# A change to a kernel

A Trainium2 kernel in raw Bass. Each change is traced through the code before it is run; then its result is given, and at the end why.

## The inputs

From the reference program:

~~~python
kernel_name = 'mk_xattn_ffn_d2_seqx_r4_d12f69'
~~~

The reference program's inputs, by name, type and shape:

~~~text
x: float32 [8, 256, 512]
ctx_2048: float32 [8, 256, 512]
L0_xattn_time_decay: float32 [512]
L0_xattn_time_first: float32 [512]
L0_ffn_sw1: float32 [256, 512]
L0_ffn_swg: float32 [256, 512]
L0_ffn_sw2: float32 [512, 256]
L0_ffn_rw1: float32 [16, 256, 128]
L0_ffn_rwg: float32 [16, 256, 128]
L0_ffn_rw2: float32 [16, 128, 256]
L0_ffn_Wg: float32 [16, 512]
L0_ffn_Wdown: float32 [128, 512]
L0_ffn_Wup: float32 [512, 128]
L0_ffn_biases: float32 [16]
L1_xattn_Wh: float32 [4, 128, 128]
L1_xattn_wg_w: float32 [512, 512]
L1_xattn_wo_w: float32 [512, 512]
L1_xattn_gn_gamma: float32 [512]
L1_xattn_gn_beta: float32 [512]
L1_ffn_Wsh_up: float32 [2, 512, 256]
L1_ffn_Wsh_down: float32 [2, 256, 512]
L1_ffn_Wrt_up: float32 [16, 512, 256]
L1_ffn_Wrt_down: float32 [16, 256, 512]
L1_ffn_W_router: float32 [512, 16]
~~~

## The kernel

This version passes the check below. Parts that the changes do not touch are left out, as marked.

~~~python
from contextlib import ExitStack
import concourse.bass as bass
from concourse import mybir
F32 = mybir.dt.float32
F32R = mybir.dt.float32r
BF16 = mybir.dt.bfloat16
I32 = mybir.dt.int32
U32 = mybir.dt.uint32
ALU = mybir.AluOpType
ACT = mybir.ActivationFunctionType
AX_X = mybir.AxisListType.X
P = 128
B, S, D = 8, 256, 512
T = B * S
NT = T // P
GT = 4
GW = GT * P
NG = NT // GT
KD = D // P
LAT, HID, E0 = 128, 256, 16
TOP0 = 8
SCALE0 = 2.5
HJ = HID // P
E1 = 16
SLOTS = 2 * NT + E1 - 1
LN_EPS = 1e-5
NEVER = -1e38
class Ticks:
    def __init__(self, sem, base=0):
        self.sem, self.base, self.n = sem, base, 0
# ... lines 31 to 34 left out
def product(pe, out, w, x, first=True, last=True):
    pe.matmul(out, w[0], x[0], start=first, stop=False)
    pe.matmul(out, w[0], x[1], start=False, stop=False)
    return pe.matmul(out, w[1], x[0], start=False, stop=last)
def whole(ap):
    return ap.bitcast(F32)
class Memory:
    def __init__(self, nc, ctx):
        self.nc, self.ctx, self.sems = nc, ctx, []
    def sb(self, name, shape, dtype=F32):
        return self.ctx.enter_context(self.nc.sbuf_tensor(name, shape, dtype))
    def pair(self, name, shape):
        return self.sb(name + "_hi", shape, F32R), self.sb(name + "_lo", shape, F32R)
    def bank(self, name, dtype=F32):
        return self.ctx.enter_context(self.nc.psum_tensor(name, [P, 512], dtype))
    def sem(self, name):
        self.sems.append(self.ctx.enter_context(self.nc.semaphore(name)))
        return self.sems[-1]
def wait_count(eng, sem, count):
    if not isinstance(count, int) or count > 0:
        eng.wait_ge(sem, count)
# ... lines 56 to 64 left out
def mix_stage(nc, kept, io):
    C_DOWN, C_SGATE, C_SUP, C_ROUTE = 0, LAT, LAT + HID, LAT + 2 * HID
    C_ALL = C_ROUTE + P
# ... lines 68 to 73 left out
    with ExitStack() as ctx:
        mem = Memory(nc, ctx)
        sb, sem = mem.sb, mem.sem
        front = mem.pair("w_front", [P, KD, C_ALL])
        raw = sb("w_raw", [P, 2, C_ROUTE + E0])
        shared_down = mem.pair("w_shared_down", [P, HJ, D])
        bias = sb("gate_bias", [P, E0])
# ... lines 81 to 89 left out
        minus_half = sb("minus_half", [P, GT])
        ctx_t = sb("ctx_t", [P, KD, GW])
        stats = sb("stats", [P, 2, GT, 6])
        meanvar = sb("meanvar", [P, 2, GT, 2])
        vareps = sb("vareps", [P, 2, GT])
        rstd = sb("rstd", [P, 2, GT])
        minus_mean = sb("minus_mean", [P, 2, GT])
        offset = sb("minus_mean_rstd", [P, 2, GT])
        xn = [sb(f"xn_{which}", [P, GT, D]) for which in range(2)]
# ... lines 99 to 107 left out
        logit_t = sb("logit_t", [E0, GW])
# ... lines 109 to 122 left out
        norm_bank = turn_bank + y_bank
# ... lines 124 to 126 left out
        set_dve, set_pool, set_act = sem("set_by_dve"), sem("set_by_pool"), sem("set_by_act")
        stats_ready, meanvar_ready, rstd_ready, vareps_ready, offset_ready, normed, turned = (
            [sem(f"{name}_{which}") for which in range(2)]
            for name in ("stats_ready", "meanvar_ready", "rstd_ready", "vareps_ready", "offset_ready", "normed", "turned"))
# ... lines 131 to 134 left out
        hi_ready, lo_ready = sem("xnt_hi_ready"), sem("xnt_lo_ready")
# ... lines 136 to 152 left out
        def flat(ap):
            return ap.rearrange("p c t -> p (c t)")
# ... lines 155 to 454 left out
        def _(pe):
# ... lines 456 to 510 left out
            def rows(g):
                pe.wait_ge(w_lo_ready, KD + HJ)
                for i in range(GT):
                    if i == 0:
                        pe.wait_ge(read_act, act_read(g, HIDDEN))
                    if i == 1:
                        pe.wait_ge(read_dve, dve_read(g, HIDDEN + 1))
                    if i == 2:
                        pe.wait_ge(read_act, act_read(g, HIDDEN + 2))
                    if i == 3:
                        pe.wait_ge(read_dve, dve_read(g, HIDDEN + 3))
                    for j in range(HJ):
                        if i == 0:
                            pe.wait_ge(hidden_ready, g * HJ + j + 1)
                        done = product(pe, out_bank[(ROWS + i) % 4][:, :],
                                       [h[:, j, i * P:(i + 1) * P] for h in hidp], [w[:, j, :] for w in shared_down],
                                       first=(j == 0), last=(j == HJ - 1))
                    done.then_inc(filled, 1)
# ... lines 529 to 560 left out
    for sem in sems:
        pool.sem_clear(sem)
def latent_moe_stage(nc, kept, io):
    HALVES = NG * HJ
    C_UP, C_GATE, C_DOWN = 0, HID, 2 * HID
    C_ALL = 2 * HID + HJ * LAT
    SPLIT_LAG, DOWN_LAG = 2, 4
    with ExitStack() as ctx:
        mem = Memory(nc, ctx)
        sb, sem = mem.sb, mem.sem
        latp = mem.pair("latent_p", [P, T])
        raw = sb("expert_raw", [P, 2, C_ALL])
# ... lines 573 to 599 left out
        def _(sp):
# ... lines 601 to 609 left out
        def _(pool):
# ... lines 611 to 627 left out
        def _(act):
# ... lines 629 to 668 left out
        def _(dve):
# ... lines 670 to 706 left out
        def _(pe):
# ... lines 708 to 745 left out
class Split:
    def __init__(self, mem, name, parts, raw=None, loaded=None):
        self.parts = parts
        self.raw = raw if raw is not None else mem.sb(name + "_raw", [P, len(parts), max(p[3] for p in parts)])
        self.first_loaded, self.rest_loaded = loaded or (mem.sem(name + "_first_loaded"), mem.sem(name + "_rest_loaded"))
        self.hi_ready, self.lo_ready = mem.sem(name + "_hi_ready"), mem.sem(name + "_lo_ready")
    def raw_part(self, n):
        _, hi, _, width = self.parts[n]
        flat = self.raw[:, n, 0:width]
        return flat.rearrange("p (k e) -> p k e", k=hi.shape[1]) if len(hi.shape) == 3 else flat
    def load(self, eng):
        for n, (src, hi, _, width) in enumerate(self.parts):
            out = self.raw_part(n) if len(src.shape) == 3 and len(hi.shape) == 3 else self.raw[:, n, 0:width]
            eng.dma_start(out, src).then_inc(self.rest_loaded if n else self.first_loaded, 16)
    def on_scalar(self, act, parts):
        for n in parts:
            if n == 0:
                act.wait_ge(self.first_loaded, 16)
            if n == 1:
                act.wait_ge(self.rest_loaded, 16 * (len(self.parts) - 1))
            act.activation(self.parts[n][1], self.raw_part(n), ACT.Copy).then_inc(self.hi_ready, 1)
    def on_pool(self, pool, parts):
        for n in parts:
            _, hi, lo, _ = self.parts[n]
            pool.wait_ge(self.hi_ready, n + 1)
            pool.tensor_tensor(lo, self.raw_part(n), whole(hi), ALU.subtract).then_inc(self.lo_ready, 1)
    def on_vector(self, dve, parts):
        for n in parts:
            _, hi, lo, _ = self.parts[n]
            dve.wait_ge(self.hi_ready, n + 1)
            dve.tensor_tensor(lo, self.raw_part(n), whole(hi), ALU.subtract).then_inc(self.lo_ready, 1)
class Norm:
    def __init__(self, mem, name, eps, passed):
        self.eps, self.passed = eps, passed
        self.stats = mem.sb(name + "_stats", [P, GT, 6])
        self.meanvar = mem.sb(name + "_meanvar", [P, GT, 2])
        self.vareps = mem.sb(name + "_vareps", [P, GT])
        self.rstd = mem.sb(name + "_rstd", [P, GT])
        self.minus_half = mem.sb(name + "_minus_half", [P, GT])
        self.stats_ready, self.meanvar_ready = mem.sem(name + "_stats_ready"), mem.sem(name + "_meanvar_ready")
        self.half_set, self.vareps_ready = mem.sem(name + "_half_set"), mem.sem(name + "_vareps_ready")
        self.rstd_ready, self.normed = mem.sem(name + "_rstd_ready"), mem.sem(name + "_normed")
    def pool_start(self, pool):
        pool.memset(self.minus_half[:, :], -0.5).then_inc(self.half_set, 1)
        pool.wait_ge(self.half_set, 1)
    def on_pool(self, pool, n):
        wait_alone(pool, self.meanvar_ready, n * GT + GT, self.passed)
        pool.tensor_scalar(self.vareps[:, :], self.meanvar[:, :, 1], self.eps, None, ALU.add).then_inc(self.vareps_ready, 1)
        pool.wait_ge(self.vareps_ready, n + 1)
        wait_count(pool, self.normed, n * GT)
        pool.tensor_tensor(self.rstd[:, :], self.vareps[:, :], self.minus_half[:, :], ALU.pow).then_inc(self.rstd_ready, 1)
    def stats_on_vector(self, dve, n, i, row):
        dve.bn_stats(self.stats[:, i, :], row).then_inc(self.stats_ready, 1)
    def meanvar_on_vector(self, dve, n, meanwhile=None):
        for i in range(GT):
            wait_alone(dve, self.stats_ready, n * GT + i + 1, self.passed)
            dve.bn_aggr(self.meanvar[:, i, :], self.stats[:, i, :]).then_inc(self.meanvar_ready, 1)
        if meanwhile is not None:
            meanwhile()
        dve.wait_ge(self.rstd_ready, n + 1)
# ... lines 806 to 811 stand in the diff
        mem = Memory(nc, ctx)
        sb, sem = mem.sb, mem.sem
        w_up, w_head, w_gate = mem.pair("w_up0", [P, D]), mem.pair("w_head", [P, D]), mem.pair("w_ogate", [P, KD, D])
        split = Split(mem, "query_w",
                      [(io["wup_t"], w_up[0][:, :], w_up[1][:, :], D),
                       (io["heads"].rearrange("h p e -> p h e"), w_head[0][:, :], w_head[1][:, :], D)]
                      + [(io["wg"][k * P:(k + 1) * P, :], w_gate[0][:, k], w_gate[1][:, k], D) for k in range(KD)])
        norm = Norm(mem, "query_norm", LN_EPS, kept.passed)
        accp = mem.pair("accp", [P, GW])
        xn = sb("xn2", [P, GT, D])
# ... lines 822 to 826 left out
        row_filled, row_added = sem("row_filled"), sem("row_added")
        turned, hi_ready, lo_ready = sem("turned2"), sem("xn2t_hi"), sem("xn2t_lo")
# ... lines 829 to 833 left out
        def _(pool):
# ... lines 835 to 843 left out
        def _(sp):
# ... lines 845 to 849 left out
        def _(act):
# ... lines 851 to 877 left out
        def _(dve):
# ... lines 879 to 904 left out
        def _(pe):
# ... lines 906 to 945 left out
def attention_stage(nc, kept, io):
    H2 = S // 2
    MASKED = S + H2
    with ExitStack() as ctx:
        mem = Memory(nc, ctx)
        sb, sem = mem.sb, mem.sem
# ... lines 952 to 979 left out
        def _(sp):
# ... lines 981 to 985 left out
        def _(pool):
# ... lines 987 to 999 left out
        def _(act):
# ... lines 1001 to 1051 left out
        def _(dve):
# ... lines 1053 to 1111 left out
        def _(pe):
# ... lines 1113 to 1153 left out
def load_shared(eng, kept, io):
    first, rest = kept.shared_loaded
    eng.dma_start(kept.shared_raw[:, 0, 0:KD * E1].rearrange("p (k e) -> p k e", k=KD),
                  io["w_router"].rearrange("(k p) e -> p k e", p=P)).then_inc(first, 16)
    for k in range(KD):
        eng.dma_start(kept.shared_raw[:, 1 + k, :], io["wsh_up"][k * P:(k + 1) * P, :]).then_inc(rest, 16)
    for j in range(2 * HID // P):
        eng.dma_start(kept.shared_raw[:, 1 + KD + j, :], io["wsh_down"][j * P:(j + 1) * P, :]).then_inc(rest, 16)
def output_stage(nc, kept, io):
    GN_EPS = 1e-3
    with ExitStack() as ctx:
        mem = Memory(nc, ctx)
        sb, sem = mem.sb, mem.sem
# ... lines 1167 to 1172 stand in the diff
        z = sb("z", [P, 2, GW])
# ... lines 1174 to 1177 left out
        turned, y_read, z_ready, z_hi, z_lo = sem("turned4"), sem("y_read"), sem("z_ready"), sem("z_hi"), sem("z_lo")
        row_filled, row_added = sem("row4_filled"), sem("row4_added")
# ... lines 1180 to 1183 left out
        def _(pool):
            norm.pool_start(pool)
            norm.on_pool(pool, 0)
            split.on_pool(pool, range(len(split.parts)))
# ... lines 1188 to 1197 stand in the diff
            split.on_scalar(act, range(len(split.parts)))
            act.wait_ge(small_loaded, 16)
            def scaled(g, c):
                n = g * KD + c
                act.wait_ge(turned, n + 1)
                wait_count(act, z_ready, n - 1)
                act.activation(yt[:, c % 2], turn_bank[c][:, :], ACT.Identity, scale=gamma_beta[:, 0, c:c + 1],
                               bias=gamma_beta[:, 1, c:c + 1]).then_inc(y_read, 1)
            def hi_part(g, slot, c):
# ... lines 1207 to 1209 left out
                act.activation(zp[slot][0][:, c], z[:, c % 2], ACT.Copy).then_inc(z_hi, 1)
            def gated(g, slot):
# ... lines 1212 to 1214 left out
                    hi_part(g, slot, c - 1)
# ... lines 1216 to 1221 stand in the diff
                for i in range(GT):
                    norm.stats_on_vector(dve, g, i, out_row(g, i))
                norm.meanvar_on_vector(dve, g, meanwhile)
                wait_count(dve, turned, g * KD)
# ... lines 1226 to 1232 left out
            def lo_part(g, slot, c):
                dve.wait_ge(z_hi, g * KD + c + 1)
                dve.tensor_tensor(zp[slot][1][:, c], z[:, c % 2], whole(zp[slot][0][:, c]), ALU.subtract).then_inc(z_lo, 1)
            def norms_and_gated(g, slot):
                if g + 1 < NG:
                    norms(g + 1, meanwhile=lambda: gate(g, 0))
                else:
                    gate(g, 0)
                for c in range(1, KD):
# ... lines 1242 to 1258 stand in the diff
                for c in range(KD):
                    wait_count(pe, y_read, (g - 1) * KD + c + 1)
                    for i in range(GT):
                        if c == 0:
                            pe.wait_ge(norm.normed, g * GT + i + 1)
                        done = pe.transpose(turn_bank[c][:, i * P:(i + 1) * P], yn[:, i, c * P:(c + 1) * P], kept.ident[:, :])
                    done.then_inc(turned, 1)
            def rows(g):
                pe.wait_ge(split.lo_ready, KD)
                for i in range(GT):
                    wait_count(pe, row_added, g * GT - GT + i + 1)
                    for k in range(KD):
                        if i == 0:
                            pe.wait_ge(z_lo, g * KD + k + 1)
                        done = product(pe, row_bank[i][:, :], [x[:, k, i * P:(i + 1) * P] for x in zp[g % 2]],
                                       [w[:, k] for w in w_out], first=(k == 0), last=(k == KD - 1))
                    done.then_inc(row_filled, 1)
# ... lines 1276 to 1280 left out
def route_stage(nc, kept, io):
    NH = 2 * HID // P
    CU, CD = KD * HID, HJ * D
    RING, SETS, BEFORE, LAST = 4, 4, 2, NG - 1
    with ExitStack() as ctx:
        mem = Memory(nc, ctx)
# ... lines 1287 to 1293 stand in the diff
        top8, index8 = sb("top8_5", [P, NT, 8]), sb("index8", [P, NT, 8], U32)
        route_gate, route_row = sb("route_gate", [P, 2, NT]), sb("route_row", [P, 2, NT], I32)
        slot_token, slot_expert, slot_place = (sb(n, [P, SLOTS], I32) for n in ("slot_token", "slot_expert", "slot_place"))
        slot_limit = sb("slot_limit", [P, E1], I32)
        expert_no, slot_no, lane_no = sb("expert_no", [P, E1]), sb("slot_no", [P, SLOTS]), sb("lane_no", [P, P])
        tile_ends, tile_no, row_no = sb("tile_ends", [P, NT + 1]), sb("tile_no", [P, NT]), sb("row_no", [P, 1])
# ... lines 1300 to 1350 stand in the diff
        member_ready, counted, ids_hot, ids_filled = sem("member_ready"), sem("counted"), sem("ids_hot"), sem("ids_filled")
# ... lines 1352 to 1364 left out
        def flat(ap):
            return ap.rearrange("p a b -> p (a b)")
        def turned_x(part, g, cols):
            if g < BEFORE:
                return xnt_early[g][part][:, :, cols]
# ... lines 1370 to 1382 stand in the diff
                    sp.wait_ge(logit_filled, g + 1)
                    sp.wait_ge(up_filled, (g + 1) * NH)
                if e == RING:
                    sp.wait_ge(planned, 1)
                if e >= RING:
                    last = sp.value_load(slot_limit[0:1, e - RING:e - RING + 1], min_val=1, max_val=SLOTS)
                    sp.wait_ge(y_ready, last)
# ... lines 1390 to 1396 left out
                sp.dma_start(out[:, j, :], kept.x[:, j, :]).then_inc(out_stored, 16)
# ... lines 1398 to 1418 stand in the diff
                    (tile_no[:, :], [[1, NT]], 0, 0), (row_no[:, :], [[1, 1]], 0, 1)):
# ... lines 1420 to 1422 left out
            pool.memset(all_ones[:, :], 1.0).then_inc(set_pool, 1)
            pool.wait_ge(set_pool, 1)
            pool.memset(keep[:, :, 0:1], 0.0)
# ... lines 1426 to 1436 stand in the diff
                pool.indirect_dma_start(rows[:, s % 2, :], None, kept.xn_dram,
# ... lines 1438 to 1444 left out
            for stored in row_stored[0] + row_stored[1]:
                pool.wait_ge(stored, 16 * NG // 2)
# ... lines 1447 to 1449 left out
            pool.wait_ge(y_stored[0], 16 * ((SLOTS + 1) // 2))
            pool.wait_ge(y_stored[1], 16 * (SLOTS // 2))
            for j in range(NT):
                fetch_back(j)
# ... lines 1454 to 1479 stand in the diff
                wait_count(act, hid_lo, n - 1)
                act.activation(hid[:, j % 2], up_bank[j % 2][:, :], ACT.Gelu).then_inc(gelu_ready, 1)
                act.wait_ge(gelu_ready, n + 1)
                if j == 0:
                    wait_count(act, row_filled, g * GT)
                act.activation(hidp[0][:, j], hid[:, j % 2], ACT.Copy).then_inc(hid_hi, 1)
# ... lines 1486 to 1493 left out
            def up_weights(s, i):
# ... lines 1495 to 1498 left out
                act.activation(w_slot[i], w_ring[:, bass.ds(place, 1), 0:CU].rearrange("p o m -> p (o m)"), ACT.Copy
                               ).then_inc(w_copied, 1)
            def hidden_and_store(s, i, more=True):
                if more:
# ... lines 1503 to 1535 stand in the diff
            hidden_and_store(1, 1)
            with act.Fori(1, SLOTS // 2) as pair:
                s = 2 * pair
                hidden_and_store(s, 0)
# ... lines 1540 to 1556 stand in the diff
                    dve.tensor_tensor(turned_x(1, g, tile_cols(i)), by_chunk(norm_bank[i][:, :]),
                                      whole(turned_x(0, g, tile_cols(i))), ALU.subtract).then_inc(lo_ready, 1)
            def split_hidden(g, chunks):
                for j in chunks:
                    dve.wait_ge(hid_hi, g * NH + j + 1)
                    dve.tensor_tensor(hidp[1][:, j], hid[:, j % 2], whole(hidp[0][:, j]), ALU.subtract).then_inc(hid_lo, 1)
            def add_rows(g, tiles):
                for i in tiles:
                    row = kept.x[:, g * GT + i, :]
                    dve.wait_ge(row_filled, g * GT + i + 1)
                    dve.tensor_tensor(row, row, row_bank[i % 2][:, :], ALU.add).then_inc(row_added, 1)
# ... lines 1568 to 1570 left out
            def along(ap, n, axis):
                shape = list(ap.shape)
# ... lines 1573 to 1579 stand in the diff
                    dve.wait_ge(plan, last - (g + 1) * GT + 1 + j)
                    found = step.tick(dve.max_index(index8[:, j], top8[:, j], logits[:, j]))
                return found
            def shift():
                peak = top8[:, :, 0]
                dve.tensor_tensor(route_gate[:, :, :], top8[:, :, 0:2].rearrange("p j c -> p c j"), along(peak, 2, 1),
                                  ALU.subtract).then_inc(shifted, 1)
                dve.tensor_tensor(logits[:, :, :], logits[:, :, :], along(peak, E1, 2), ALU.subtract).then_inc(shifted, 1)
            def weigh():
                dve.wait_ge(exped, 2)
                on(dve.tensor_reduce(total_exp[:, :], probs[:, :, :], AX_X, ALU.add))
                on(dve.reciprocal(total_exp[:, :], total_exp[:, :]))
                on(dve.tensor_tensor(route_gate[:, :, :], route_gate[:, :, :], along(total_exp[:, :], 2, 1), ALU.mult))
            def members(g, found):
                part = slice(g * GT, (g + 1) * GT)
                dve.wait_ge(plan, found)
                on(dve.tensor_copy(choice[:, :, part], index8[:, part, 0:2].rearrange("p j c -> p c j")))
                on(dve.tensor_tensor(picked[:, :, part], along(along(expert_no[:, :], GT, 1), 2, 1),
                                     along(choice[:, :, part], E1, 3), ALU.is_equal))
                dve.tensor_tensor(member[:, part], picked[:, 0, part], picked[:, 1, part], ALU.add).then_inc(member_ready, 1)
# ... lines 1600 to 1649 left out
            def result(s, i):
                dve.wait_ge(y_filled, s + 1)
                stored = (s - i) * 8
                wait_count(dve, y_stored[i], stored)
                dve.tensor_copy(y[:, i, :], row_bank[i][:, :]).then_inc(y_ready, 1)
            def combine(tiles):
                for j in tiles:
                    i, row = j % SETS, kept.x[:, j, :]
                    dve.wait_ge(row_added, j + 1)
                    dve.wait_ge(picks_fetched[i], (j // SETS) * 32 + 32)
                    dve.scalar_tensor_tensor(row, picks[:, i, 0, :], route_gate[:, 0, j:j + 1], row,
                                             ALU.mult, ALU.add).then_inc(half, 1)
# ... lines 1662 to 1679 stand in the diff
            split_hidden(0, (3,))
            place()
            add_rows(0, (0, 1))
            dve.wait_ge(split.lo_ready, len(split.parts))
            number_lanes()
            add_rows(0, (2,))
            for stored in row_stored[0]:
                dve.wait_ge(stored, 16 * NG // 2)
# ... lines 1688 to 1692 left out
            on(dve.scalar_tensor_tensor(slot_token[:, :], plan_bank[:, SLOTS:2 * SLOTS], float(P), id_part[:, :],
                                        ALU.mult, ALU.add))
            dve.sem_inc(planned, 1)
            split_hidden(1, range(NH))
            shift()
# ... lines 1698 to 1704 stand in the diff
            turned_rows(3, 1)
            result(1, 1)
            with dve.Fori(1, SLOTS // 2 - 1) as pair:
# ... lines 1708 to 1712 left out
            turned_rows(SLOTS - 1, 0)
# ... lines 1714 to 1719 stand in the diff
                combine((1 + i,))
# ... lines 1721 to 1729 left out
        @block.tensor
# ... lines 1731 to 1759 stand in the diff
                    n = g * NH + j
                    wait_count(pe, gelu_ready, n - 1)
                    for k in range(KD):
                        done = product(pe, up_bank[j % 2][:, :], [w[:, k, j * P:(j + 1) * P] for w in w_up],
                                       [turned_x(part, g, slice(0, GW))[:, k] for part in range(2)],
                                       first=(k == 0), last=(k == KD - 1))
                    done.then_inc(up_filled, 1)
            def down_part(g, tiles=range(GT)):
                pe.wait_ge(split.lo_ready, len(split.parts))
                for i in tiles:
                    wait_count(pe, row_added, g * GT + i - 1)
                    for j in range(NH):
                        if i == 0:
                            pe.wait_ge(hid_lo, g * NH + j + 1)
                        done = product(pe, row_bank[i % 2][:, :], [h[:, j, i * P:(i + 1) * P] for h in hidp],
                                       [w[:, j] for w in w_down], first=(j == 0), last=(j == NH - 1))
# ... lines 1776 to 1782 stand in the diff
                          ).then_inc(counted, 1)
# ... lines 1784 to 1824 left out
                    down(s - 1, 1 - i, place_of(s - 1))
# ... lines 1826 to 1849 stand in the diff
            down_part(1, (1,))
# ... lines 1851 to 1868 left out
def build(nc, io):
    kept = Kept()
    with ExitStack() as ctx:
        mem = Memory(nc, ctx)
        kept.gate_dram = nc.dram_tensor("gate_scratch", [E0, T], F32).ap()
        kept.xn_dram = nc.dram_tensor("xn_scratch", [T, D], F32).ap()
        kept.y_dram = nc.dram_tensor("y_scratch", [SLOTS * P, D], F32).ap()
        kept.passed = mem.sem("passed")
        kept.x = mem.sb("x_rows", [P, NT, D])
        kept.ident = mem.sb("ident", [P, P])
        kept.ones = mem.sb("ones", [P, P])
        with ExitStack() as latent_ctx:
# ... lines 1881 to 1883 left out
            with ExitStack() as att_ctx:
# ... lines 1885 to 1887 left out
                kept.head_raw, kept.ctx_raw = att.sb("head_raw", [P, D]), att.sb("ctx_raw", [P, T])
                kept.head_loaded, kept.ctx_loaded = att.sem("head_loaded"), att.sem("first_ctx_loaded")
                query_stage(nc, kept, io)
# ... lines 1891 to 1905 stand in the diff
    import numpy as np
# ... lines 1907 to 1910 left out
    turned = table.transpose(2, 0, 1)
# ... lines 1912 to 1914 left out
    def rows(x):
        return np.ascontiguousarray(x)
# ... lines 1917 to 1945 left out
    arrays, io = {}, {}
    for name, a in layouts(inputs).items():
        arrays["in_" + name] = a
        io[name] = nc.dram_tensor("in_" + name, a.shape, mybir.dt.from_np(a.dtype), kind="ExternalInput").ap()
# ... lines 1950 to 1953 left out
~~~

## The check

Each version is built for the chip and then run in the instruction-level simulator with its race detector on. The run must end, and the outputs must be finite and agree with the reference within bounds. A version can fail by a data race, a semaphore race, a deadlock, NaN or inf, wrong values, a read of memory that it has not written, or a refusal by the build. The simulator fills memory that was never written with NaN and refuses most reads of bytes that still belong to an earlier tile.

## Change 1, to the kernel above

~~~diff
--- before.py
+++ after.py
@@ -806,6 +806,42 @@
     def rows_on_vector(self, dve, i, row, out):
         dve.tensor_scalar(out, row, self.meanvar[:, i, 0:1], self.rstd[:, i:i + 1],
                           ALU.subtract, ALU.mult).then_inc(self.normed, 1)
+class RouterNorm:
+    def __init__(self, mem):
+        self.stats, self.meanvar = mem.sb("route_stats", [P, NT, 6]), mem.sb("route_meanvar", [P, NT, 2])
+        self.vareps, self.minus_mean, self.minus_half, self.rstd, self.offset = (mem.sb("route_" + n, [P, NT]) for n in (
+            "vareps", "minus_mean", "minus_half", "rstd", "offset"))
+        self.rows = mem.sb("route_rows_even", [P, GT, D])
+        self.stats_ready, self.meanvar_ready = mem.sem("route_stats_ready"), mem.sem("route_meanvar_ready")
+        self.half_set, self.vareps_ready = mem.sem("route_half_set"), mem.sem("route_vareps_ready")
+        self.rstd_ready, self.offset_ready = mem.sem("route_rstd_ready"), mem.sem("route_offset_ready")
+        self.normed = [mem.sem(f"route_normed{g}") for g in range(NG)]
+        self.row_stored = [[mem.sem(f"row5_stored{b}_{i}") for i in range(GT)] for b in range(2)]
+    def stats_on_vector(self, dve, x, tiles):
+        for n in tiles:
+            dve.bn_stats(self.stats[:, n, :], x[:, n, :]).then_inc(self.stats_ready, 1)
+    def means_on_vector(self, dve, g):
+        for n in range(g * GT, (g + 1) * GT):
+            dve.wait_ge(self.stats_ready, n + 1)
+            dve.bn_aggr(self.meanvar[:, n, :], self.stats[:, n, :]).then_inc(self.meanvar_ready, 1)
+    def pool_start(self, pool):
+        pool.memset(self.minus_half[:, :], -0.5).then_inc(self.half_set, 1)
+        pool.wait_ge(self.half_set, 1)
+    def factors_on_pool(self, pool, g):
+        part = slice(g * GT, (g + 1) * GT)
+        pool.wait_ge(self.meanvar_ready, g * GT + GT)
+        pool.tensor_scalar(self.vareps[:, part], self.meanvar[:, part, 1], LN_EPS, None, ALU.add).then_inc(self.vareps_ready, 1)
+        pool.tensor_scalar(self.minus_mean[:, part], self.meanvar[:, part, 0], -1.0, None, ALU.mult).then_inc(self.vareps_ready, 1)
+        pool.wait_ge(self.vareps_ready, 2 * g + 2)
+        pool.tensor_tensor(self.rstd[:, part], self.vareps[:, part], self.minus_half[:, part], ALU.pow).then_inc(self.rstd_ready, 1)
+        pool.wait_ge(self.rstd_ready, g + 1)
+        pool.tensor_tensor(self.offset[:, part], self.minus_mean[:, part], self.rstd[:, part], ALU.mult).then_inc(self.offset_ready, 1)
+    def row_on_scalar(self, act, x, n, out):
+        act.activation(out, x[:, n, :], ACT.Identity, scale=self.rstd[:, n:n + 1], bias=self.offset[:, n:n + 1]
+                       ).then_inc(self.normed[n // GT], 1)
+    def row_on_vector(self, dve, x, n, out):
+        dve.tensor_scalar(out, x[:, n, :], self.meanvar[:, n, 0:1], self.rstd[:, n:n + 1],
+                          ALU.subtract, ALU.mult).then_inc(self.normed[n // GT], 1)
 def query_stage(nc, kept, io):
     FILLS = 2 * KD
     with ExitStack() as ctx:
@@ -1167,6 +1203,7 @@
         w_out = mem.pair("w_out", [P, KD, D])
         split = Split(mem, "out_w", [(io["wo"][k * P:(k + 1) * P, :], w_out[0][:, k], w_out[1][:, k], D) for k in range(KD)])
         norm = Norm(mem, "out_norm", GN_EPS, kept.passed)
+        shared, router = kept.shared_split, kept.router_norm
         gamma_beta = sb("gamma_beta", [P, 2, KD])
         yn = sb("yn", [P, GT, D])
         yt = sb("yt", [P, 2, GW])
@@ -1188,10 +1225,19 @@
             norm.on_pool(pool, 1)
             with pool.Fori(2, NG) as g:
                 norm.on_pool(pool, g)
+            router.pool_start(pool)
+            router.factors_on_pool(pool, 0)
+            shared.on_pool(pool, range(3))
+            router.factors_on_pool(pool, 1)
+            shared.on_pool(pool, range(3, 1 + KD))
+            router.factors_on_pool(pool, 2)
         @block.sync
         def _(sp):
             split.load(sp)
             load_shared(sp, kept, io)
+            for i in range(GT):
+                sp.wait_ge(router.normed[0], i + 1)
+                sp.dma_start(kept.xn_dram[i * P:(i + 1) * P, :], router.rows[:, i, :]).then_inc(router.row_stored[0][i], 16)
         @block.scalar
         def _(act):
             act.dma_start(gamma_beta[:, :, :], io["gamma_beta"]).then_inc(small_loaded, 16)
@@ -1216,6 +1262,11 @@
                 hi_part(g, slot, KD - 1)
             for g in range(NG):
                 gated(g, g % 2)
+            act.wait_ge(norm.normed, NT)
+            shared.on_scalar(act, range(len(shared.parts)))
+            act.wait_ge(router.offset_ready, 1)
+            for i in range(GT):
+                router.row_on_scalar(act, kept.x, i, router.rows[:, i, :])
         @block.vector
         def _(dve):
             def norms(g, meanwhile=None):
@@ -1242,17 +1293,35 @@
                     gate(g, c)
                     lo_part(g, slot, c - 1)
                 lo_part(g, slot, KD - 1)
-            def rows(g):
-                for i in range(GT):
+            def rows(g, tiles=range(GT)):
+                for i in tiles:
                     row = kept.x[:, g * GT + i, :]
                     dve.wait_ge(row_filled, g * GT + i + 1)
                     dve.tensor_tensor(row, row, row_bank[i][:, :], ALU.add).then_inc(row_added, 1)
+            def router_stats(first, last):
+                dve.wait_ge(row_added, last + 1)
+                router.stats_on_vector(dve, kept.x, range(first, last + 1))
             norms(0)
             norms_and_gated(0, 0)
-            for g in range(1, NG):
+            for g in range(1, NG - 1):
                 norms_and_gated(g, g % 2)
                 rows(g - 1)
-            rows(NG - 1)
+            norms_and_gated(NG - 1, 1)
+            rows(NG - 2, range(3))
+            router_stats(0, 3)
+            router.means_on_vector(dve, 0)
+            rows(NG - 2, (3,))
+            router_stats(4, 6)
+            rows(NG - 1, (0,))
+            router_stats(7, 8)
+            router.means_on_vector(dve, 1)
+            rows(NG - 1, (1,))
+            router_stats(9, 11)
+            router.means_on_vector(dve, 2)
+            rows(NG - 1, (2,))
+            router_stats(12, 13)
+            rows(NG - 1, (3,))
+            dve.wait_ge(row_added, NT)
         @block.tensor
         def _(pe):
             def turns(g):
@@ -1287,7 +1356,6 @@
         sb, sem = mem.sb, mem.sem
         w_up, w_down, w_route, xnt_late, hid = kept.w_shup, kept.w_shdown, kept.w_route, kept.xnt_late, kept.hid
         hidp = mem.pair("hid5p", [P, NH, GW])
-        logit_t = sb("logit5_t", [E1, GW])
         logits = sb("logits5", [P, NT, E1])
         probs = sb("probs5", [P, NT, E1])
         total_exp = sb("total_exp", [P, NT])
@@ -1300,51 +1368,37 @@
         keep = sb("keep", [P, E1, NT])
         before_me, all_ones = sb("before_me", [P, P], BF16), sb("all_ones", [P, P], BF16)
         choice = sb("choice", [P, 2, NT])
-        picked = sb("picked", [P, 2, NT, E1])
+        picked, wide = kept.picked, kept.wide
         member = sb("member", [P, NT, E1], BF16)
         counts = sb("counts", [P, E1, NT])
         base = sb("base", [P, NT, E1])
-        wide = sb("wide", [P, SLOTS, E1])
         tiles, slot_end, slot_start = sb("tiles5", [P, E1]), sb("slot_end", [P, E1]), sb("slot_start", [P, E1])
         slot_of, slot_high = sb("slot_of", [P, SLOTS]), sb("slot_high", [P, SLOTS])
         rank, first, skip, lane = (sb(n, [P, 2, NT]) for n in ("rank", "first_slot", "skip_slots", "lane"))
         id_part = sb("id_part", [P, SLOTS])
-        stats, meanvar = sb("route_stats", [P, NT, 6]), sb("route_meanvar", [P, NT, 2])
-        vareps, minus_mean, minus_half, rstd, offset = (sb("route_" + n, [P, NT]) for n in (
-            "vareps", "minus_mean", "minus_half", "rstd", "offset"))
-        split = Split(mem, "shared_w",
-                      [(io["w_router"].rearrange("(k p) e -> p k e", p=P), w_route[0][:, :, 0:E1],
-                        w_route[1][:, :, 0:E1], KD * E1)]
-                      + [(io["wsh_up"][k * P:(k + 1) * P, :], w_up[0][:, k], w_up[1][:, k], D) for k in range(KD)]
-                      + [(io["wsh_down"][j * P:(j + 1) * P, :], w_down[0][:, j], w_down[1][:, j], D) for j in range(NH)],
-                      raw=kept.shared_raw, loaded=kept.shared_loaded)
+        split, router = kept.shared_split, kept.router_norm
+        row_stored = router.row_stored
         with ExitStack() as early_ctx:
             early = Memory(nc, early_ctx)
             xnt_early = [early.pair(f"xn3t_early{g}", [P, KD, GW]) for g in range(BEFORE)]
-            xn = early.sb("xn3", [P, 2, GT, D])
+            xn = [router.rows, early.sb("xn3_odd", [P, GT, D])]
         w_ring = sb("w_ring", [P, RING, CU + CD])
-        rows = sb("slot_rows", [P, 2, D])
         xt = [sb(f"slot_xt{i}", [P, KD, P]) for i in range(2)]
         mid_t = [sb(f"slot_mid_t{i}", [P, HJ, P]) for i in range(2)]
-        y = sb("slot_y", [P, 2, D])
+        rows, y = router.rows[:, 0:2], router.rows[:, 2:4]
         w_slot = [hid[:, :, :].rearrange("p n t -> p (n t)"), sb("slot_w_up", [P, CU])[:, :]]
         picks = kept.picks
         lane_hot = split.raw[:, 0:4, :].rearrange("p n m -> p (n m)").bitcast(BF16).rearrange("p (c j l) -> p c j l", c=2, j=NT)
-        slot_ids = xn[:, 0].rearrange("p n d -> p (n d)")[:, 0:2 * NT * SLOTS].bitcast(BF16).rearrange(
+        slot_ids = xn[1][:, :, :].rearrange("p n d -> p (n d)")[:, 0:2 * NT * SLOTS].bitcast(BF16).rearrange(
             "p (c j h s) -> p c j h s", c=2, j=NT, h=2)
         turn_bank = [mem.bank(f"turn5{i}") for i in range(2)]
         logit_bank, plan_bank = mem.bank("logit5"), mem.bank("plan5")
         up_bank = [mem.bank(f"up5{i}") for i in range(2)]
         row_bank = [mem.bank(f"row5{i}") for i in range(2)]
         norm_bank = turn_bank + row_bank
-        set_pool, pad_set = sem("set5_pool"), sem("pad5_set")
-        stats_ready, meanvar_ready, half_set = sem("route_stats_ready"), sem("route_meanvar_ready"), sem("route_half_set")
-        vareps_ready, rstd_ready, offset_ready = sem("route_vareps_ready"), sem("route_rstd_ready"), sem("route_offset_ready")
-        normed = sem("route_normed")
-        row_stored = [[sem(f"row5_stored{b}_{i}") for i in range(GT)] for b in range(2)]
+        set_pool = sem("set5_pool")
         turned, hi_ready, lo_ready = sem("turned5"), sem("xn3t_hi"), sem("xn3t_lo")
         logit_filled, logit_read = sem("logit_filled"), sem("logit_read")
-        logit_turned, logits_ready = sem("logit_turned"), sem("logits_ready")
         up_filled, gelu_ready, hid_hi, hid_lo = sem("up5_filled"), sem("gelu_ready"), sem("hid5_hi"), sem("hid5_lo")
         row_filled, row_added = sem("row5_filled"), sem("row5_added")
         shifted, exped, plan = sem("shifted"), sem("exped"), sem("plan_steps")
@@ -1370,13 +1424,15 @@
             return xnt_late[part][:, :, slice((g - BEFORE) * GW + cols.start, (g - BEFORE) * GW + cols.stop)]
         def tile_cols(i):
             return slice(i * P, (i + 1) * P)
+        def filled_logits(g):
+            return (logit_bank, plan_bank)[g % 2][:, 0:GT * E1].rearrange("p (i e) -> p i e", i=GT)
         @block.sync
         def _(sp):
             out_rows = kept.xn_dram.rearrange("(n p) d -> p n d", p=P)
-            for g in range(NG):
-                for i in range(GT):
-                    sp.wait_ge(normed, g * GT + i + 1)
-                    sp.dma_start(out_rows[:, g * GT + i, :], xn[:, g % 2, i, :]).then_inc(row_stored[g % 2][i], 16)
+            for g in range(1, NG):
+                for i in range(GT):
+                    sp.wait_ge(router.normed[g], i + 1)
+                    sp.dma_start(out_rows[:, g * GT + i, :], xn[g % 2][:, i, :]).then_inc(row_stored[g % 2][i], 16)
             for e in range(E1):
                 if e < RING and e % (RING // BEFORE) == 0:
                     g = e // (RING // BEFORE)
@@ -1398,21 +1454,6 @@
             sp.wait_ge(out_stored, 16 * NT)
         @block.gpsimd
         def _(pool):
-            def norm_factors(g):
-                part = slice(g * GT, (g + 1) * GT)
-                pool.wait_ge(meanvar_ready, g * GT + GT)
-                pool.tensor_scalar(vareps[:, part], meanvar[:, part, 1], LN_EPS, None, ALU.add).then_inc(vareps_ready, 1)
-                pool.tensor_scalar(minus_mean[:, part], meanvar[:, part, 0], -1.0, None, ALU.mult).then_inc(vareps_ready, 1)
-                pool.wait_ge(vareps_ready, 2 * g + 2)
-                pool.tensor_tensor(rstd[:, part], vareps[:, part], minus_half[:, part], ALU.pow).then_inc(rstd_ready, 1)
-                pool.wait_ge(rstd_ready, g + 1)
-                pool.tensor_tensor(offset[:, part], minus_mean[:, part], rstd[:, part], ALU.mult).then_inc(offset_ready, 1)
-            pool.memset(minus_half[:, :], -0.5).then_inc(half_set, 1)
-            for part in w_route:
-                pool.memset(part[:, :, E1:P].bitcast(F32), 0.0).then_inc(pad_set, 1)
-            pool.wait_ge(half_set, 1)
-            norm_factors(0)
-            split.on_pool(pool, range(1))
             for tile, pattern, base_value, per_partition in (
                     (expert_no[:, :], [[1, E1]], 0, 0), (slot_no[:, :], [[1, SLOTS]], 0, 0),
                     (lane_no[:, :], [[1, P]], 0, 0), (tile_ends[:, :], [[P, NT + 1]], 0, 0),
@@ -1426,11 +1467,7 @@
             pool.memset(tile_ends[:, 0:1], -1.0)
             pool.affine_select(out=before_me[:, :], in_=kept.ones[:, :], pattern=[[1, P]], compare_op=ALU.is_gt,
                                fill=0.0, base=0, channel_multiplier=-1).then_inc(set_pool, 1)
-            norm_factors(1)
-            split.on_pool(pool, range(1, 3))
-            norm_factors(2)
-            split.on_pool(pool, range(3, 1 + KD))
-            norm_factors(3)
+            router.factors_on_pool(pool, NG - 1)
             split.on_pool(pool, range(1 + KD, len(split.parts)))
             def fetch(s):
                 wait_count(pool, row_turned, s - 1)
@@ -1454,26 +1491,15 @@
         @block.scalar
         def _(act):
             def normed_x(g):
-                act.wait_ge(offset_ready, g + 1)
-                for i in range(GT):
-                    n = g * GT + i
-                    if g >= 2:
-                        act.wait_ge(turned, n - 2 * GT + 1)
-                        act.wait_ge(row_stored[g % 2][i], 16)
-                    act.activation(xn[:, g % 2, i, :], kept.x[:, n, :], ACT.Identity, scale=rstd[:, n:n + 1],
-                                   bias=offset[:, n:n + 1]).then_inc(normed, 1)
+                act.wait_ge(router.offset_ready, g + 1)
+                for i in range(GT):
+                    act.wait_ge(turned, (g - 2) * GT + i + 1)
+                    act.wait_ge(row_stored[g % 2][i], 16)
+                    router.row_on_scalar(act, kept.x, g * GT + i, xn[g % 2][:, i, :])
             def high_x(g):
                 for i in range(GT):
                     act.wait_ge(turned, g * GT + i + 1)
                     act.activation(turned_x(0, g, tile_cols(i)), by_chunk(norm_bank[i][:, :]), ACT.Copy).then_inc(hi_ready, 1)
-            def logits_copy(g):
-                act.wait_ge(logit_filled, g + 1)
-                wait_count(act, logit_turned, g)
-                act.activation(logit_t[:, :], logit_bank[0:E1, :], ACT.Copy).then_inc(logit_read, 1)
-            def turned_logits(g):
-                act.wait_ge(logit_turned, g + 1)
-                act.activation(flat(logits[:, g * GT:(g + 1) * GT, :]), plan_bank[:, g * GT * E1:(g + 1) * GT * E1], ACT.Copy
-                               ).then_inc(logits_ready, 1)
             def gelu(g, j):
                 n = g * NH + j
                 act.wait_ge(up_filled, n + 1)
@@ -1503,33 +1529,19 @@
                     up_weights(s + 1, 1 - i)
                 hidden(s, i)
                 store(s - 1, 1 - i)
-            split.on_scalar(act, range(len(split.parts)))
-            normed_x(0)
-            normed_x(1)
             high_x(0)
             normed_x(2)
             high_x(1)
             normed_x(3)
-            logits_copy(0)
             high_x(2)
-            turned_logits(0)
-            logits_copy(1)
             high_x(3)
-            turned_logits(1)
-            logits_copy(2)
-            turned_logits(2)
-            gelu(0, 0)
-            logits_copy(3)
-            turned_logits(3)
-            for j in range(1, NH):
-                gelu(0, j)
-            for j in range(NH):
-                gelu(1, j)
-            act.wait_ge(shifted, 2)
-            act.activation(flat(probs[:, :, :]), flat(logits[:, :, :]), ACT.Exp).then_inc(exped, 1)
-            act.activation(flat(route_gate[:, :, :]), flat(route_gate[:, :, :]), ACT.Exp).then_inc(exped, 1)
+            for g in range(BEFORE):
+                for j in range(NH):
+                    gelu(g, j)
             act.wait_ge(planned, 1)
             act.wait_ge(hid_lo, BEFORE * NH)
+            for stored in row_stored[1]:
+                act.wait_ge(stored, 16 * NG // 2)
             up_weights(0, 0)
             up_weights(1, 1)
             hidden(0, 0)
@@ -1540,17 +1552,18 @@
                 hidden_and_store(s + 1, 1)
             hidden_and_store(SLOTS - 1, 0, more=False)
             store(SLOTS - 1, 0)
+            act.wait_ge(shifted, 2)
+            act.activation(flat(probs[:, :, :]), flat(logits[:, :, :]), ACT.Exp).then_inc(exped, 1)
+            act.activation(flat(route_gate[:, :, :]), flat(route_gate[:, :, :]), ACT.Exp).then_inc(exped, 1)
             for g in range(BEFORE, NG):
                 for j in range(NH):
                     gelu(g, j)
         @block.vector
         def _(dve):
-            def x_stats(g):
-                for n in range(g * GT, (g + 1) * GT):
-                    dve.bn_stats(stats[:, n, :], kept.x[:, n, :]).then_inc(stats_ready, 1)
-                for n in range(g * GT, (g + 1) * GT):
-                    dve.wait_ge(stats_ready, n + 1)
-                    dve.bn_aggr(meanvar[:, n, :], stats[:, n, :]).then_inc(meanvar_ready, 1)
+            def normed_x(g):
+                dve.wait_ge(router.rstd_ready, g + 1)
+                for i in range(GT):
+                    router.row_on_vector(dve, kept.x, g * GT + i, xn[g % 2][:, i, :])
             def low_x(g):
                 for i in range(GT):
                     dve.wait_ge(hi_ready, g * GT + i + 1)
@@ -1573,7 +1586,9 @@
                 shape.insert(axis, n)
                 return ap.unsqueeze(axis).to_broadcast(shape)
             def best(g):
-                dve.wait_ge(logits_ready, g + 1)
+                dve.wait_ge(logit_filled, g + 1)
+                dve.tensor_copy(logits[:, g * GT:(g + 1) * GT, :], filled_logits(g)).then_inc(logit_read, 1)
+                dve.wait_ge(logit_read, g + 1)
                 for j in range(g * GT, (g + 1) * GT):
                     last = step.tick(dve.max(top8[:, j], logits[:, j]))
                 for j in range(g * GT, (g + 1) * GT):
@@ -1662,18 +1677,19 @@
                     dve.wait_ge(half, j + 1)
                     dve.scalar_tensor_tensor(row, picks[:, i, 1, :], route_gate[:, 1, j:j + 1], row,
                                              ALU.mult, ALU.add).then_inc(added, 1)
-            for g in range(NG):
-                x_stats(g)
+            router.stats_on_vector(dve, kept.x, range(NT - 2, NT))
+            router.means_on_vector(dve, NG - 1)
+            normed_x(1)
             low_x(0)
             low_x(1)
+            dve.wait_ge(set_pool, 2)
+            members(0, best(0))
             low_x(2)
-            members(0, best(0))
+            members(1, best(1))
             low_x(3)
-            members(1, best(1))
             members(2, best(2))
-            split_hidden(0, (0,))
             members(3, best(3))
-            split_hidden(0, (1,))
+            split_hidden(0, (0, 1))
             plan_rows()
             split_hidden(0, (2,))
             plan_tiles()
@@ -1698,7 +1714,6 @@
             add_rows(1, (0,))
             turned_rows(0, 0)
             add_rows(1, (1,))
-            weigh()
             turned_rows(1, 1)
             turned_rows(2, 0)
             result(0, 0)
@@ -1714,6 +1729,7 @@
             for s in range(SLOTS - 3, SLOTS):
                 result(s, s % 2)
             add_rows(1, (2, 3))
+            weigh()
             combine((0,))
             for i in range(GT):
                 split_hidden(2, (i,))
@@ -1731,29 +1747,20 @@
         def _(pe):
             def x_turns(g):
                 for i in range(GT):
-                    pe.wait_ge(normed, g * GT + i + 1)
+                    pe.wait_ge(router.normed[g], i + 1)
                     wait_count(pe, lo_ready, (g - 1) * GT + i + 1)
                     for c in range(KD):
-                        done = pe.transpose(norm_bank[i][:, c * P:(c + 1) * P], xn[:, g % 2, i, c * P:(c + 1) * P],
+                        done = pe.transpose(norm_bank[i][:, c * P:(c + 1) * P], xn[g % 2][:, i, c * P:(c + 1) * P],
                                             kept.ident[:, :])
                     done.then_inc(turned, 1)
             def logits_part(g):
-                pe.wait_ge(lo_ready, g * GT + GT)
-                pe.wait_ge(split.lo_ready, 1)
-                pe.wait_ge(pad_set, 2)
-                wait_count(pe, logit_read, g)
-                for k in range(KD):
-                    done = product(pe, logit_bank[:, :], [w[:, k] for w in w_route],
-                                   [turned_x(part, g, slice(0, GW))[:, k] for part in range(2)],
-                                   first=(k == 0), last=(k == KD - 1))
+                wait_count(pe, logit_read, g - 1)
+                for i in range(GT):
+                    pe.wait_ge(lo_ready, g * GT + i + 1)
+                    for k in range(KD):
+                        done = product(pe, filled_logits(g)[:, i], [turned_x(part, g, tile_cols(i))[:, k] for part in range(2)],
+                                       [w[:, k] for w in w_route], first=(k == 0), last=(k == KD - 1))
                 done.then_inc(logit_filled, 1)
-            def turn_logits(g):
-                pe.wait_ge(logit_read, g + 1)
-                for i in range(GT):
-                    n = g * GT + i
-                    done = pe.transpose(plan_bank[:, n * E1:(n + 1) * E1], logit_t[:, i * P:(i + 1) * P],
-                                        kept.ident[0:E1, 0:E1])
-                done.then_inc(logit_turned, 1)
             def up_part(g, chunks=range(NH)):
                 pe.wait_ge(split.lo_ready, 1 + KD)
                 for j in chunks:
@@ -1776,7 +1783,6 @@
                     done.then_inc(row_filled, 1)
             def count_members():
                 pe.wait_ge(member_ready, NG)
-                pe.wait_ge(logits_ready, NG)
                 pe.wait_ge(set_pool, 2)
                 pe.matmul(plan_bank[:, 0:NT * E1], before_me[:, :], flat(member[:, :, :]), start=True, stop=True)
                 pe.matmul(plan_bank[:, NT * E1:2 * NT * E1], all_ones[:, :], flat(member[:, :, :]), start=True, stop=True
@@ -1826,24 +1832,18 @@
             x_turns(0)
             x_turns(1)
             logits_part(0)
+            x_turns(2)
+            logits_part(1)
+            x_turns(3)
+            logits_part(2)
+            logits_part(3)
             up_part(0, (0,))
-            x_turns(2)
-            turn_logits(0)
-            logits_part(1)
-            up_part(0, (1,))
-            x_turns(3)
-            turn_logits(1)
-            logits_part(2)
-            turn_logits(2)
-            logits_part(3)
-            turn_logits(3)
-            up_part(0, (2,))
             count_members()
-            up_part(0, (3,))
+            up_part(0, (1, 2, 3))
             down_part(0)
-            up_part(1, (0, 1, 2))
+            up_part(1, (0,))
             sum_ids()
-            up_part(1, (3,))
+            up_part(1, (1, 2, 3))
             down_part(1, (0,))
             pe.wait_ge(planned, 1)
             turn(0, 0)
@@ -1891,15 +1891,26 @@
                 attention_stage(nc, kept, io)
         with ExitStack() as route_ctx:
             route = Memory(nc, route_ctx)
+            kept.w_route = route.pair("w_route", [P, KD, E1])
             kept.w_shup, kept.w_shdown = route.pair("w_shup", [P, KD, D]), route.pair("w_shdown", [P, KD, D])
             kept.xnt_late = route.pair("xn3t_late", [P, KD, T // 2])
             kept.hid = route.sb("hid5", [P, 2, GW])
-            kept.w_route = route.pair("w_route", [P, KD, P])
+            kept.wide = route.sb("wide", [P, SLOTS, E1])
+            kept.picked = route.sb("picked", [P, 2, NT, E1])
             with ExitStack() as raw_ctx:
                 kept.shared_raw = Memory(nc, raw_ctx).sb("shared_w_raw", [P, 1 + 2 * KD, D])
             kept.picks = route.sb("picks", [P, 4, 2, D])
             kept.shared_rest = route.sb("shared_w_rest", [P, D])
             kept.shared_loaded = route.sem("shared_w_first_loaded"), route.sem("shared_w_rest_loaded")
+            kept.shared_split = Split(
+                route, "shared_w",
+                [(io["w_router"].rearrange("(k p) e -> p k e", p=P), kept.w_route[0][:, :, :], kept.w_route[1][:, :, :],
+                  KD * E1)]
+                + [(io["wsh_up"][k * P:(k + 1) * P, :], kept.w_shup[0][:, k], kept.w_shup[1][:, k], D) for k in range(KD)]
+                + [(io["wsh_down"][j * P:(j + 1) * P, :], kept.w_shdown[0][:, j], kept.w_shdown[1][:, j], D)
+                   for j in range(2 * HID // P)],
+                raw=kept.shared_raw, loaded=kept.shared_loaded)
+            kept.router_norm = RouterNorm(route)
             output_stage(nc, kept, io)
             route_stage(nc, kept, io)
 def decay_mask():
~~~

### Trace

1. The diff in order.
 - `RouterNorm`: new SBUF `route_stats`, `route_meanvar`, five [P, NT] tiles and `route_rows_even` [P, 4, 512]; semaphores `normed[g]` and `row_stored[2][4]`.
 - `output_stage` Pool: `router.pool_start`, `factors_on_pool` 0 to 2, `shared.on_pool` 0 to 4. SP: four stores of group 0. ACT: the shared hi parts and the rows of group 0. DVE: `rows` split by tile, `router_stats`, `means_on_vector`.
 - `route_stage` allocation: `logit_t` and local stats removed; `picked`, `wide`, `split` now from `kept`; `xn` is a list; `rows`, `y` are views of `router.rows`; `slot_ids` lies on `xn[1]`.
 - `route_stage` engines: the logits are made as [token, expert] directly, in `logit_bank` and `plan_bank` alternately; ACT loses the logit copies; the Exp and `weigh` move to the end; DVE computes `normed_x(1)`.
 - `build`: `w_route` shrinks to E1 columns; `kept.wide`, `kept.picked`, `kept.shared_split`, `kept.router_norm` are added.

2. Constants: NT = 16, GT = 4, NG = 4, KD = 4, NH = 4, SLOTS = 47. `shared_split` has 1 + 4 + 4 = 9 parts.
 `route` semaphores outlive both stages. `output_stage` has `small_loaded`, `turned` and others of its own, so no name is shared with the route semaphores.

3. Space. Removed from route: `logit5_t` 2048 B and `w_route` from 2·4·128·4 = 4096 B to 2·4·16·4 = 512 B. `slot_rows` and `slot_y` (4096 B each) become views of `route_rows_even` (8192 B), and `xn3` drops from 16384 to 8192 B, inside a scope that `w_ring` later overlays.
 Live during `output_stage` in addition: `wide` 47·16·4 = 3008, `picked` 2·16·16·4 = 2048, `route_rows_even` 8192, stats 384 + 128 + 320, less 3584 for `w_route`: about 10.5 KB. The total for that stage cannot be formed because lines are left out. In `route_stage` the growth is negative.

4. Does `raw_ctx` matter? `shared_raw` is allocated, freed, then `picks` (16384 B) and `shared_rest` (2048 B) overlay it: 18432 B, equal to 9·512·4. `picks` is first written by `fetch_back` late, after the split has read. `wide` and `picked` are allocated before it, so they do not lie under it. That layout keeps its form.

5. `row_stored` totals. Bank 0 has groups 0 and 2, bank 1 groups 1 and 3. Each `row_stored[b][i]` reaches 32 = `16 * NG // 2`. Group 0's increment is made by SP in `output_stage`, and group 2's in `route_stage`. ACT `normed_x(2)` waits `row_stored[0][i] >= 16`, the store of group 0; nothing else increments it earlier, since group 2's store needs `router.normed[2]`, which follows. Group 3 waits `row_stored[1][i] >= 16`. Closed.

6. `normed[g]` as a per-row count: group 0 is by ACT alone, group 1 by DVE alone, groups 2 and 3 by ACT alone. Each value i + 1 comes from one engine in order, so `sp.wait_ge(router.normed[g], i + 1)` identifies the row. Closed.

7. `router_stats(first, last)`: `dve.wait_ge(row_added, last + 1)`. `rows(NG - 2, range(3))` adds rows 8, 9, 10, so `row_added` can reach 11, and `router_stats(0, 3)` needs 4. Calls: (4,6) needs 7, (7,8) needs 9, (9,11) needs 12, (12,13) needs 14; by then rows up to 14 have been issued. Stats order: 0–3, 4–6, 7–8, 9–11, 12–13, then 14, 15 in the next stage: 16 in order, so `stats_ready >= n + 1` holds for row n. `means_on_vector(dve, 1)` needs 8 and has 9; group 2 needs 12 and has 12; group 3 needs 16. The ending `dve.wait_ge(row_added, NT)` covers 14 and 15. Closed.

8. `rows(g - 1)` used to follow `norms_and_gated(g)`; the loop now runs g = 1, 2, and group 3 stands outside with slot 1 = 3 % 2. Afterwards rows 8 to 15 are all added. PE `rows(g)` waits `row_added >= g*GT - GT + i + 1`: for g = 3, i = 0 that is 9. DVE adds row 8 first, then row 12 after row 11. No cycle.

9. ACT in `output_stage`: `act.wait_ge(norm.normed, NT)` precedes `shared.on_scalar`. `norm.normed` is incremented by `rows_on_vector` sixteen times, the last in `norms(3)`, before this code of ACT finishes. What the wait is for is overlay or load ordering; satisfiable. `on_scalar` waits `first_loaded >= 16` and `rest_loaded >= 128`, from `load_shared`: 4 + 4 = 8 transfers. Equal to 16·8.

10. Pool order: `factors_on_pool(0)` waits `meanvar_ready >= 4`, given after DVE's row 10. `shared.on_pool(range(3))` waits `hi_ready` 1 to 3 from ACT, which needs no Pool result. ACT then waits `offset_ready >= 1`, given first by Pool. `factors_on_pool(2)` needs 12, which DVE reaches. All proceed.
 `vareps_ready >= 2g + 2` is by one engine. `offset` reads `minus_mean` covered by that wait, and `rstd_ready >= g + 1` covers `rstd`. ACT reads `rstd` and `offset` behind `offset_ready`. DVE `normed_x` waits `rstd_ready`, and reads `meanvar`, its own; `rstd_ready` follows Pool's wait on `meanvar_ready`, so DVE's write completed. Closed.

11. ACT reads `kept.x` rows 0–3 after `offset_ready`, which follows `meanvar_ready`, `stats_ready` and `row_added`. For group 2: rows 8–11, covered through `stats` of 12. Group 3 likewise.

12. Does the stage end guard buffers? SP's stores of group 0 are not waited for at the end of `output_stage`. `router.rows` is rewritten by ACT only behind `row_stored[0][i] >= 16`. `xn_dram` is fetched after Pool waits all of `row_stored` for 32. The source buffer outlives the stage, so the store may remain in flight.

13. `shared.on_pool` stops at 1 + KD = 5; `route_stage` continues `range(1 + KD, 9)`. `lo_ready` stays in order. In `logits_part` the old `pe.wait_ge(split.lo_ready, 1)` is gone. Part 0's `lo` is written by Pool in `output_stage`. Is it ordered for PE? In `route_stage` PE first waits `router.normed[0] >= 1`, from ACT, which follows `offset_ready >= 1` only, before `shared.on_pool`. Next `lo_ready` of x waits on DVE `low_x(0)`, after `normed_x(1)`, which waits `rstd_ready >= 2`. Pool's `factors_on_pool(1)` comes after `shared.on_pool(range(3))`; Pool's `lo` for part 0 incremented a semaphore nobody waited on there. The stage boundary is a block end; whether it drains engines lies in the omitted `with` lines and the builder, though the passing code already handed `kept.x` across with `x_stats` reading it without a wait. That is DVE's own write, however, so it proves less.
 Another passing handoff: `shared_raw` is re-read behind its semaphores. The SBUF freed at the end of a stage and reused by another engine needs a barrier or covering waits, since new tensors such as `probs` overlay `output_stage`'s freed ones. Pool's early iota writes into reused SBUF had no wait on PE's last reads. So stages must be separated by a barrier at block end. Closed on that necessity.

14. Logits matmul: output `filled_logits(g)[:, i]` is [128, 16], stationary x tile [128, 128], moving `w[:, k]` [128, 16]. `product(pe, out, w, x)` takes w[0]x[0], w[0]x[1], w[1]x[0]: valid. float32r operands, moving width 16, even. Four groups, one per tile i, go into one bank one after another, each starting with `start=True`, at disjoint columns. Per the Trainium skill's PSUM page, `first_mm` clears bits and not data, and each group is finished before the next opens. Correct.

15. Bank alternation: g = 2 writes `logit_bank` after `wait_count(pe, logit_read, 1)`; g = 3 needs 2. DVE `best(g)` reads after `logit_filled >= g + 1`. PE order: `logits_part(0)`, `x_turns(2)`, `logits_part(1)`, `x_turns(3)`, `logits_part(2)`. DVE order: low_x(0), low_x(1), `set_pool >= 2`, best(0), low_x(2), best(1), low_x(3), best(2), best(3).
 `logits_part(2)` needs x `lo_ready` 12 and `logit_read` 1: both precede. `x_turns(2)` needs `lo_ready` of group 1: available. `x_turns(3)` needs group 2's `lo_ready`, after best(0), which needs `logits_part(0)`, issued before. best(1) needs `logits_part(1)`, issued before `x_turns(3)`. low_x(3) needs `x_turns(3)`. No cycle.

16. ACT: high_x(0), normed_x(2), high_x(1), normed_x(3), high_x(2), high_x(3). `normed_x(2)` waits `turned >= i + 1` and `row_stored`. `normed_x(3)` waits `turned` 5 to 8 and `row_stored[1] >= 16`, supplied by `x_turns(1)` and SP. PE `x_turns(1)` needs `lo_ready` 1 to 4 from DVE. Fine.

17. `count_members` writes `plan_bank` with start. Earlier `plan_bank` held logits of g = 1 and 3; `member_ready >= NG` follows best(3), which read them with `logit_read` waited. `wait(logits_ready)` is therefore replaceable.

18. Pool memory `set_pool >= 2` wait on DVE before `members` reading `expert_no`: Pool's iota instructions precede the `set_pool` increments, and Pool waits `set_pool >= 1`; lines 1420–1422 are omitted. Pool engine cores work on their own partitions, but completion of the later instruction on all cores follows the earlier one's shares in order per core. `number_lanes` ran formerly without that; harmless.

19. `slot_ids` moved to `xn[1]`, an [P, 2048] fp32 tile: 2·16·2·47 = 3008 BF16 = 1504 words, fitting. Group 3 rows there are read by PE (`turned`) and by the SP store. DVE writes it in lines left out after `for stored in row_stored[0]: dve.wait_ge(stored, 16 * NG // 2)`.  
 The write is DVE's; its guards are printed as `for stored in row_stored[0]:` / `dve.wait_ge(stored, 16 * NG // 2)`, and the diff leaves them unchanged. Formerly `slot_ids` lay on `xn[:, 0]`, whose last reader by DMA is group 2's store, counted by `row_stored[0]`. Now the tile is `xn[1]`, whose last DMA reader is group 3's store, counted by `row_stored[1]` reaching 32.

20. Does another path order the group 3 stores before DVE's write? Waits on `row_stored[1]` stand in ACT `normed_x(3)` (16, group 1's store only), in ACT after `planned`, and in Pool before the fetches. `planned` is incremented by DVE after `slot_token` is formed from the sums of these ids, so both later waits come too late. DVE's other waits before it are `split.lo_ready >= 9` (Pool, before its store waits), `row_filled` and `hid_hi`: PE and ACT progress, none of which needs the store complete. PE's own reads of `xn[1]` are ordered through `turned`, `hi_ready`, `lo_ready`. The DMA read is not: the DMA page states that only the full semaphore count shows completion.
 The lines that fill `slot_ids` are left out, but a write must precede `sum_ids`, and it is not covered by any printed wait.

21. Remaining places. `rows` and `y` on `router.rows`: Pool waits all stores, and DVE's `y` follows `row_stored[0] >= 32`. `w_slot[1]` near `xn3_odd` is guarded by ACT's new wait on `row_stored[1]`. The Exp and `weigh` move together before `combine`; ACT's Exp precedes its gelu of group 2, and `weigh` waits `exped >= 2`: no cycle.

22. The weak points are the unseen SBUF total in `output_stage` and the `slot_ids` overwrite. The second follows from printed waits on every schedule, as an unordered DVE write against the group 3 store's read of `xn[1]`. The forecast is a data race.

Verdict before the run: it fails with a data race (chance of passing: 10 in 100).

### Result

The version failed with a data race.

~~~text
RaceCondition: Single-core race (core 0)
WRITE(xn3_odd) without proper synchronization with prior op READ(xn3_odd) that updates row5_stored1_0 to 32, but this WRITE only waited on row5_stored1_0 >= 16. The prior op is SDMA packets on HWDGE queue of SP (qSPDynamicHW) engines 0,1,2,3,4,5,6,7,8,9,10,11,12,13,14,15 (#78 on engine 0).
Prior Instruction I-5840 :  SP DMACopy wait:S[route_normed3]>=1 out=[dt.float32@xn_scratch_set+786432:[[512, 128], [1, 512]]] in=[dt.float32@xn3_odd_set:[[2048, 128], [1, 512]]] queue=qSPDynamicHW mode=Copy oob_is_err=True cce_op=AluOpType.bypass single_packet=False ant_dge_precooked=True  update:S[row5_stored1_0]+=16
Current Instruction I-6944 : DVE TensorTensor wait:S[row5_stored0_3]>=32 out=[dt.bfloat16@xn3_odd_set+47:[[4096, 128], [94, 32], [1, 47]]] in=[dt.float32@slot_no_set:[[47, 128], [0, 2], [0, 16], [1, 47]], dt.float32@first_slot_set:[[32, 128], [1, 32], [0, 47]]] op=AluOpType.is_equal  update:S[plan_steps]++1
~~~

## Trying a fix

Step 20 found this fault. Prior `I-5840` is SP's group 3 store, raising `row5_stored1_0` to 32. DVE's `I-6944` write of `slot_ids` in `xn3_odd` had bank 1 covered only to 16, its printed wait being `row5_stored0_3` at 32. DVE must await bank 1 as well.

~~~diff
--- before.py
+++ after.py
@@ -1700,5 +1700,5 @@
             number_lanes()
             add_rows(0, (2,))
-            for stored in row_stored[0]:
+            for stored in row_stored[0] + row_stored[1]:
                 dve.wait_ge(stored, 16 * NG // 2)
             number_slots()
~~~

DVE will wait for 32 on all eight store semaphores, so every group 3 read of `xn[1]` ends before `slot_ids` is written. Keeping bank 0 also protects `y`, now on `router.rows`. Those stores need ACT's `normed_x(3)` and SP, neither of which waits for this DVE point, so no cycle appears. No count or space changes. The remaining risk is a later fault in the moved `weigh` or the reused buffers, hidden until now. Chance of passing: 88 in 100.

The patched version passed the check.

The run confirms that the wider wait cures the reported race; the patched version was not run on a chip. The patch gives up only the overlap of DVE's work from this point with group 3's stores; the `slot_ids` view stays on `xn[1]`. The bank 0 waits stood there before, so they add no order, and the run did not test whether `y` needs them. The printed lines show no other place to mend.

## Why change 1 failed

The rule comes from the Trainium skill's DMA page: only the full increment of a DMA's semaphore shows that the transfer is complete. Before the change `slot_ids` lay on `xn[:, 0]`, the half whose stores the unchanged wait counts. On a chip the output could come out wrong: slot bits could reach `xn_dram`, which the later fetches read (not run).

The trace in hindsight. Step 19 decided it by pairing the moved view with the unchanged `row_stored[0]` wait, and step 20 searched for another path.

Steps 10 and 13 have false words. Step 10: ACT "needs no Pool result". ACT first waits `norm.normed` at NT = 16, which needs `rstd` from Pool's `norm.on_pool`; those calls stand earlier in Pool's queue, so the conclusion of no cycle stands. Step 13: Pool's iota writes "had no wait on PE's last reads". Before the change `norm_factors(0)` stood ahead of them and waited `meanvar_ready`, which DVE raises only after its wait for all of `row_filled`. Of Pool's writes in `route_stage`, only those ahead of that wait, such as the memset of `minus_half`, could show that a barrier is needed, and the lines that would place them over freed memory are not all printed.

Step 20 assumed that Pool's `row_stored[1]` wait follows `planned`, which the printed lines do not show. Its list of DVE's other waits also leaves out `rstd_ready`, `hi_ready`, `set_pool`, `logit_filled`, `counted` and the waits on DVE's own steps; none of these needs group 3's store, so its conclusion stands. Steps 13 and 18 lean on left-out lines: the stage barrier, and iota against `number_lanes`. The message confirms the unseen DVE write of step 19. The patched version keeps the new handoffs and the unseen space total of step 22, so neither fails this check.

To carry over. When a scratch view moves to another half of a double buffer, check that a wait on some path before its first write covers the last DMA read of that half, to that store's full count.
